# A change to a kernel

A Trainium2 kernel in raw Bass. Each change is traced through the code before it is run; then its result is given, and at the end why.

## The inputs

From the reference program:

~~~python
kernel_name = 'mk_gnn_resnorm_d4_gnn_r64_8f9c4b'
~~~

The reference program's inputs, by name, type and shape:

~~~text
x: float32 [100000, 64]
src: int32 [50000]
dst: int32 [50000]
edge_attr_16: float32 [50000, 16]
edge_attr_64: float32 [50000, 64]
L0_gnn_W_msg: float32 [128, 64]
L0_gnn_b_msg: float32 [64]
L0_gnn_W_upd: float32 [128, 64]
L0_gnn_b_upd: float32 [64]
L0_gnn_gamma: float32 [64]
L0_gnn_beta: float32 [64]
L1_gnn_W: float32 [64, 256]
L1_gnn_W_edge: float32 [16, 256]
L1_gnn_att_src: float32 [4, 64]
L1_gnn_att_dst: float32 [4, 64]
L1_gnn_att_edge: float32 [4, 64]
L1_gnn_bias: float32 [256]
L1_gnn_Wp: float32 [256, 64]
L1_gnn_bp: float32 [64]
L1_gnn_gamma: float32 [64]
L1_gnn_beta: float32 [64]
L2_gnn_Wq: float32 [64, 64]
L2_gnn_bq: float32 [64]
L2_gnn_Wk: float32 [64, 64]
L2_gnn_bk: float32 [64]
L2_gnn_Wv: float32 [64, 64]
L2_gnn_bv: float32 [64]
L2_gnn_We: float32 [16, 64]
L2_gnn_be: float32 [64]
L2_gnn_Wskip: float32 [64, 64]
L2_gnn_bskip: float32 [64]
L2_gnn_Wbeta: float32 [192, 1]
L2_gnn_gamma: float32 [64]
L2_gnn_beta_bn: float32 [64]
L3_gnn_We1: float32 [64, 64]
L3_gnn_be1: float32 [64]
L3_gnn_We2: float32 [64, 64]
L3_gnn_be2: float32 [64]
L3_gnn_Wn: float32 [64, 64]
L3_gnn_bn: float32 [64]
L3_gnn_Wc: float32 [64, 64]
L3_gnn_bc: float32 [64]
L3_gnn_Wo: float32 [64, 64]
L3_gnn_bo: float32 [64]
~~~

## The kernel

This version passes the check below. Parts that the changes do not touch are left out, as marked.

~~~python
from contextlib import ExitStack
import numpy as np
import concourse.bass as bass
from concourse import mybir
from concourse.alu_op_type import AluOpType as ALU
F32 = mybir.dt.float32
I32 = mybir.dt.int32
ACT = mybir.ActivationFunctionType
AX = mybir.AxisListType
N, E, D = 100000, 50000, 64
W = 500
TE = 125
J = W // TE
L = 4
NB = E // W
NQ = NB // 2
H1, H2 = 4, 8
# ... lines 18 to 24 left out
class Chain:
    def __init__(self, *stages):
        self.stages = stages
        self.k = len(stages)
    def at(self, i, lane, stage=None):
        return i * self.k + (FIRST_COUNT[lane] + (self.stages.index(stage) + 1 if stage else 0))
LN_STEPS = ("cen", "sq", "var", "ln", "rstd", "norm")
def ln_names(k):
    return tuple(f"{s}{k}" for s in LN_STEPS)
def program(nc, x, xT, src, dst, ea16T, ea64T, w, out):
    ctx = ExitStack()
    with ctx:
        def sb(name, shape, dt=F32):
# ... lines 38 to 49 left out
        XD, XS, WD, Y, H, SQ = (lanes(n, W) for n in ("XD", "XS", "WD", "Y", "H", "SQ"))
        BIG1, BIG2 = lanes("BIG1", 1024), lanes("BIG2", 1024)
        S = [[b[:, c:c + W] for b in (BIG1[l], BIG2[l]) for c in (0, 512)] for l in range(L)]
        MX = lanes("MX", W + 1)
        RW = lanes("RW", 2 * W)
        MA, MB, MC = (lanes(n, W) for n in ("MA", "MB", "MC"))
        EA, EAS = (lanes(n, W) for n in ("EA", "EAS"))
        TILE, TILEO = (lanes(n, J * 128) for n in ("TILE", "TILEO"))
        ROWS = lanes("ROWS", 2 * J * 128)
        PA = [ctx.enter_context(nc.psum_tensor(f"PA{l}", [128, 512], F32)) for l in range(L)]
        PB = [ctx.enter_context(nc.psum_tensor(f"PB{l}", [128, 512], F32)) for l in range(L)]
# ... lines 61 to 67 left out
        g_sum = mat(128)
        a_src, a_dst, a_self = mat(36), mat(36), mat(36)
        a_edge, a_cnt = mat(36), mat(36)
        w_q, w_k, w_v, w_skip, w_ek, w_ev = (mat(128) for _ in range(6))
# ... lines 72 to 81 left out
        STATD = sb("STATD", [128, 2, NB])
        STATE = sb("STATE", [128, 2, NQ])
        STATF = sb("STATF", [128, 2, NQ])
# ... lines 85 to 107 left out
        CARRY = {n: sem("carry_" + n) for n in ("agg0", "hold1", "mx1", "den1", "eas1", "s10", "s11", "s12", "s13", "hold2",
# ... lines 109 to 114 left out
        class Phase:
            def __init__(self, tag, full, tail, products, *stages):
                self.chain = Chain(*stages)
                self.at, self.k = self.chain.at, self.chain.k
                pe = {n: 1 for n in stages if n[:-1] in ("cen", "var")} | products
                self.begins = [0]
                for n in stages:
                    self.begins.append(self.begins[-1] + (10 * pe[n] + 2 if n in pe else 7))
                self.window = self.begins[-1]
                self.lag = [l * self.window // L for l in range(L)]
                self.full, self.tail = full, tail
                self.s = [sem(f"{tag}_chain{l}") for l in range(L)]
                self.load = [sem(f"{tag}_load{l}") for l in range(L)]
                self.got = [sem(f"{tag}_gather{l}") for l in range(L)]
                self.store = [sem(f"{tag}_store{l}") for l in range(L)]
            def n(self, l):
                return self.full + (l < self.tail)
            def end(self, l):
                return self.at(self.n(l), l)
            def place(self, prev):
                return self.begins[self.chain.stages.index(prev) + 1]
            def weave(self, body, parts):
                runs = [[0, l, late, body(i, l)] for i, l, late in parts]
                for run in runs:
                    run[0] = next(run[3])
                while runs:
                    run = min(runs, key=lambda r: r[0] + self.lag[r[1]] - self.window * r[2])
                    try:
                        run[0] = run[3].send((run[0] + self.lag[run[1]] >= self.window) == run[2])
                    except StopIteration:
                        runs.remove(run)
            def loop(self, eng, body, whole=None):
                self.weave(body, [(0, l, False) for l in range(L)])
                whole = whole or self.full
                with eng.Fori(0, whole - 1) as i:
                    self.weave(body, [(i, l, True) for l in range(L)] + [(i + 1, l, False) for l in range(L)])
                for n in range(whole, self.full + 2):
                    self.weave(body, [(n - 1, l, True) for l in range(L) if n - 1 < self.n(l)] +
                               [(n, l, False) for l in range(L) if n < self.n(l)])
        out_steps = ("outT", "rows")
        elu_steps = ("proj", "elu_e", "elu_l", "elu", "elu_res")
# ... lines 156 to 180 stand in the diff
                   *ssp_names("c"), "cen2", "cb2", "sq2", "var2", "ln2", "rstd2", "norm2", *out_steps)
        P4 = Phase("d3", *nodes, dict(tT=2, cen1=2, outT=1), "tT", "cat", "catu", "lrelu", *ln_names(1),
                   "cen2", "cb2", "sq2", "var2", "ln2", "rstd2", "norm2", *out_steps)
        for P_, n_ in ((P0, 2), (P1, 2), (P2, 2), (PD, 8), (P4, 2)):
            P_.stores, P_.credit = n_, n_
        P3.stores, P3.credit = 2 * J, 0
        block = ctx.enter_context(nc.Block())
        NWDMA_TOTAL = 3 + 4 + 3 * H1 + 3 + H1 + 6 + 6 + 4 + 2 * 16 + 2 * 3
        def pair(i, lane, back=False):
            return (NQ - 1 - lane) - i * L if back else i * L + lane
# ... lines 191 to 206 left out
        def wait_phase_done(eng, P, stores=True):
            for l in range(L):
                eng.wait_ge(P.s[l], P.end(l))
                if stores:
                    eng.wait_ge(P.store[l], 16 * (P.credit + P.stores * P.n(l)))
        NWDMA_TOTAL = 12 * 2 + 3 * H1 + 3 + H1 + 4 + 3 + 4 + 2 * 16 + 2 * 3
        @block.sync
        def _(sp):
# ... lines 215 to 274 left out
            for k, m in enumerate((w_ek, w_ev)):
                for half in range(2):
                    sp.dma_start(m[64 * half + 16:64 * half + 17, HALF[half]],
                                 ROWS[0][0:1, 64 * k:64 * k + 64]).then_inc(bias_row_in, 16)
            sp.wait_ge(bias_row_in, 16 * 4)
            def first_credit(P):
                for l in range(L):
                    sp.sem_inc(P.s[l], FIRST_COUNT[l])
                    if P.credit:
                        sp.sem_inc(P.store[l], 16 * P.credit)
            def waited(P, i, l, stage):
                sp.wait_ge(P.s[l], P.at(i, l, stage))
                sp.nop(nofuse=True)
            def run(P, loads, used, *stores):
# ... lines 289 to 291 left out
                def body(i, l):
                    for stage, act in sorted([(used, more), *stores], key=lambda e: P.place(e[0])):
                        if (yield P.place(stage)):
                            waited(P, i, l, stage)
# ... lines 296 to 301 left out
            def store(P, l, o, a):
                sp.dma_start(o, a).then_inc(P.store[l], 16)
# ... lines 304 to 339 left out
            wait_phase_done(sp, P1)
# ... lines 341 to 346 left out
            def late2(i, l):
                for half, hs in enumerate(HALF):
                    sp.dma_start(S[l][3][hs, :], mask_of(LAST, 64, pair(i, l), half)).then_inc(late_mask[l], 16)
# ... lines 350 to 379 left out
        def _(g):
# ... lines 381 to 430 left out
            def free(P, i, l, stage):
                g.wait_ge(P.s[l], P.at(i, l, stage))
# ... lines 433 to 469 left out
            def scat_map(i, l, value):
                b = pair(i, l)
                g.tensor_copy(RINGI[:, l, 0, 0:J], SCATI[:, bass.ds(b * J, J)]).then_inc(idx_ready, 1)
                g.tensor_copy(RINGV[:, l, :, :], MAPV[:, bass.ds(b * J, J), :]).then_inc(idx_ready, 1)
# ... lines 474 to 481 left out
            with g.Fori(0, NB // L - 1) as i:
                for l in range(L):
                    g.wait_ge(map_moved[l], i * (16 * J) + 16 * J)
                    g.nop(nofuse=True)
                    scat_map(i + 1, l, i * (2 * L) + (done + 2 * L + 2 * (l + 1)))
            for l in range(L):
                g.wait_ge(map_moved[l], 16 * J * (NB // L))
# ... lines 489 to 510 left out
            wait_phase_done(g, P1)
# ... lines 512 to 518 left out
            def scatter3(i, l, value):
                indices(l, 1, SCATI[:, bass.ds(pair(i, l) * J2, J2)], value)
                g.wait_ge(P3.s[l], P3.at(i, l, "rows"))
                g.nop(nofuse=True)
                for h in range(2):
                    for j in range(J):
                        c = (2 * j + h) * D
                        g.indirect_dma_start(out, bass.IndirectOffsetOnAxis(RINGI[:, l, 1, h * J + j:h * J + j + 1], 0),
                                             ROWS[l][0:TE, c:c + D], None, bounds_check=N - 1, oob_is_err=False)\
                            .then_inc(P3.store[l], 16)
            def scattered(l, value):
                g.wait_ge(P3.store[l], value)
# ... lines 531 to 563 left out
        def _(t):
            t.wait_ge(built, 4)
            def after(P, i, l, stage, odd=False):
                t.wait_ge(P.s[l], P.at(i, l, stage))
                if odd:
                    t.nop(nofuse=True)
            def mm(o, a, b, start=True, stop=True):
                return t.matmul(o, a, b, start=start, stop=stop)
            t.wait_ge(starts, 1)
            t.transpose(PA[0][0:1, 0:NB], XS[1][0:NB, W - 1:W], IDN[0:NB, 0:NB]).then_inc(ptr, 1)
            t.wait_ge(starts, 2)
            mm(PA[1][0:NB, 0:1], XS[2][0:1, 0:NB], ONES[0:1, 0:1]).then_inc(ptr, 1)
# ... lines 576 to 599 left out
            for hs in HALF:
                for h in range(H1):
                    mm(PA[2][hs, 0:1], wp[0:64, 64 * h:64 * h + 64], v[f"hb{h}"][0:64, :], start=h == 0,
                       stop=h == H1 - 1)
                mm(PA[2][hs, 1:2], w_e2t[0:64, :], v["m64"][0:64, :])
                mm(PA[2][hs, 2:3], w_o[0:64, :], v["m64"][0:64, :])
                last = mm(PA[3][hs, 0:64], w_oT[0:64, :], CEN[0:64, 0:64])
            last.then_inc(ptr, 1)
            t.wait_ge(derived, 2)
            for k, n_ in enumerate(("t0", "b0", "b1")):
                mm(PB[2][:, k:k + 1], CEN[:, :], v[n_])
            mm(PB[3][:, 0:1], w_oc, v["sp0"]).then_inc(ptr, 1)
            def pe(P, i, l, prev, f):
# ... lines 613 to 618 stand in the diff
                if gathers:
                    t.wait_ge(P.got[l], i * (16 * gathers) + 16 * gathers)
                t.wait_ge(P.s[l], P.at(i, l))
            def turn(o, cols_in):
                for j in range(J):
                    last = t.transpose(o[:, j * TE:(j + 1) * TE], cols_in(j), IDN[0:TE, 0:TE])
                return last
            def sum_mm(o, *pairs):
                for k, (a_, b_) in enumerate(pairs):
                    last = mm(o, a_, b_, start=k == 0, stop=k == len(pairs) - 1)
# ... lines 629 to 636 left out
            def outT(P, i, l, prev, y, pool=PA):
                if (yield P.place(prev)):
                    after(P, i, l, prev, True)
                    back_turn(pool[l], y[l]).then_inc(P.s[l], 1)
            def both_tiles(P, i, l, loads, gathers):
                if (yield 0):
                    fresh(P, i, l, loads, gathers)
                    turn(PA[l], lambda j: TILE[l][0:TE, j * 128:(j + 1) * 128])
                    turn(PB[l], lambda j: TILEO[l][0:TE, j * 128:(j + 1) * 128]).then_inc(P.s[l], 1)
            def layer0(i, l):
                P = P0
                yield from both_tiles(P, i, l, 0, 4 * J)
                yield from pe(P, i, l, "cato", lambda l: sum_mm(PA[l][:, 0:W], (w_msgs, XS[l][:, :]), (w_msgd, XD[l][:, :])))
                yield from pe(P, i, l, "agg1", lambda l: sum_mm(PA[l][:, 0:W], (w_updx, XD[l][:, :]), (w_upda, H[l][:, :])))
                yield from ln_pe(P, i, l, 1, "updrelu", (Y,))
                yield from ln_pe(P, i, l, 2, "res1", (Y,))
                yield from outT(P, i, l, "norm2", Y)
            P0.loop(t, layer0)
            def dense(i, l):
                P = PD
                if (yield 0):
                    fresh(P, i, l, 2, 0)
# ... lines 659 to 670 stand in the diff
            def head(h):
                return B4[0:36, 128 * h:128 * h + 128]
            def layer1(i, l):
                P = P1
                yield from both_tiles(P, i, l, 10, 2 * J)
# ... lines 676 to 695 stand in the diff
                yield from ln_pe(P, i, l, 4, "res3", (H,))
                yield from outT(P, i, l, "norm4", H)
            P1.loop(t, layer1)
            def layer2(i, l):
                P = P2
                yield from both_tiles(P, i, l, 12, 4 * J)
                yield from pe(P, i, l, "own", lambda l: turn(PA[l], lambda j: DTILE[l][0:TE, j * 128:(j + 1) * 128]))
                yield from pe(P, i, l, "hold1", lambda l: mm(PA[l][:, 0:W], w_q, XD[l][:, :]))
                def kv(l):
                    sum_mm(PB[l][:, 0:W], (w_k, XS[l][:, :]), (w_ek, EA[l][:, :]))
                    return sum_mm(PA[l][:, 0:W], (w_v, XS[l][:, :]), (w_ev, EA[l][:, :]))
                yield from pe(P, i, l, "qb", kv)
                yield from pe(P, i, l, "vc", lambda l: mm(PA[l][0:40, 0:W], HSEL[:, :], H[l][:, :]))
                def weights(l):
                    mm(PA[l][:, 0:W], B8[0:40, :], RW[l][0:40, W:2 * W])
                    return mm(PB[l][:, 0:W], B8[0:40, :], RW[l][0:40, 0:W])
                yield from pe(P, i, l, "den1", weights)
# ... lines 713 to 720 stand in the diff
            def x_and_u(l, tile):
                turn(PB[l], lambda j: tile[l][0:TE, j * 256:j * 256 + 128])
                return turn(PA[l], lambda j: tile[l][0:TE, j * 256 + 128:j * 256 + 256])
            t.wait_ge(fin, 1)
            mm(PA[0][:, 0:2], ADD2, SUMS[:, 0:2]).then_inc(bn_done, 1)
            t.wait_ge(fin, 4)
            def dense3(i, l):
                P = P4
                if (yield 0):
                    fresh(P, i, l, 4, 0)
                    x_and_u(l, BIG1).then_inc(P.s[l], 1)
                yield from ln_pe(P, i, l, 1, "lrelu", (XD, XS), PA, PB)
                yield from pe(P, i, l, "norm1", lambda l: mm(PA[l][:, 0:W], CEN[:, :], Y[l][:, :]))
                yield from pe(P, i, l, "sq2", lambda l: mm(PB[l][:, 0:W], AVG[:, :], SQ[l][:, :]))
                yield from outT(P, i, l, "norm2", Y)
            P4.loop(t, dense3)
            def layer3(i, l):
                P = P3
                def linear(prev, pool, weight, y):
                    yield from pe(P, i, l, prev, lambda l: mm(pool[l][:, 0:W], weight, y[l][:, :]))
                if (yield 0):
                    fresh(P, i, l, 8, 2 * J)
# ... lines 743 to 749 stand in the diff
                yield from linear("f1s", PB, w_e2, H)
                yield from linear("f2s", PA, w_n, XD)
                yield from linear("agg1", PB, w_c, XD)
                yield from pe(P, i, l, "cs", lambda l: sum_mm(PA[l][:, 0:W], (w_oc, H[l][:, :]), (CEN[:, :], Y[l][:, :])))
                yield from linear("sq2", PB, AVG[:, :], SQ)
                yield from outT(P, i, l, "norm2", Y)
            P3.loop(t, layer3)
        @block.scalar
        def _(a):
            a.preload_act_table_set("natural_log_exp_and_others")
            def each(P, i, l, prev, o, in_, f, **kw):
                if (yield P.place(prev)):
                    a.wait_ge(P.s[l], P.at(i, l, prev))
                    a.activation(o(l), in_(l), f, **kw).then_inc(P.s[l], 1)
# ... lines 764 to 766 left out
            a.activation(v["sp0"], v["sp0"], ACT.Exp, scale=-1.0).then_inc(bc_steps, 1)
            a.wait_ge(bc_steps, 2)
            a.activation(v["sp0"], v["sp0"], ACT.Ln, bias=1.0).then_inc(bc_steps, 1)
            a.wait_ge(built, 4)
            def on(buf, rows=128):
                return lambda l: buf[l][0:rows, 0:W]
            def ln_act(P, i, l, k, cpool=PB, vpool=PA, bias=0.0):
                yield from each(P, i, l, f"cen{k}", on(SQ), on(cpool), ACT.Square, bias=bias)
                yield from each(P, i, l, f"var{k}", on(SQ), on(vpool), ACT.Ln, bias=v["eps"])
# ... lines 776 to 782 stand in the diff
                yield from ln_act(P, i, l, 2, bias=v["cb0"])
            P0.loop(a, layer0)
            def gate(P, i, l):
# ... lines 786 to 799 stand in the diff
                return pool[l][0:TE, 0:J * 128].rearrange("p (jh c) -> p jh c", c=D)
            def dense(i, l):
                P = PD
                yield from each(P, i, l, "upd", on(Y), on(PA), ACT.Relu, bias=v["bupd"])
                yield from ln_act(P, i, l, 1)
                yield from ln_act(P, i, l, 2, bias=v["cb0"])
# ... lines 806 to 823 stand in the diff
                yield from each(P, i, l, "lcnt", on(SQ, 36), on(SQ, 36), ACT.Exp, scale=-1.0)
                yield from each(P, i, l, "g2", lambda l: RW[l][0:36, :], lambda l: RW[l][0:36, :], ACT.Exp)
                yield from each(P, i, l, "dsum", on(Y, 36), on(Y, 36), ACT.Ln)
                yield from each(P, i, l, "dln", on(Y, 36), on(Y, 36), ACT.Exp, scale=-1.0)
                yield from elu_exp(P, i, l)
# ... lines 829 to 838 stand in the diff
                yield from each(P, i, l, "dw", lambda l: RW[l][0:40, :], lambda l: RW[l][0:40, :], ACT.Exp)
                yield from each(P, i, l, "s1", on(SQ, 40), on(Y, 40), ACT.Ln, bias=v["tiny"][0:40, :])
# ... lines 841 to 848 stand in the diff
            a.wait_ge(fin, 5)
            a.activation(v["bs"], v["bs"], ACT.Exp, scale=-0.5).then_inc(fin, 1)
            def last_ln(P, i, l, bias):
                yield from each(P, i, l, "cen2", on(H), on(PA), ACT.Identity, bias=bias)
                yield from each(P, i, l, "cb2", on(SQ), on(H), ACT.Square)
                yield from each(P, i, l, "var2", on(SQ), on(PB), ACT.Ln, bias=v["eps"])
                yield from each(P, i, l, "ln2", on(SQ), on(SQ), ACT.Exp, scale=-0.5)
            def dense3(i, l):
                yield from ln_act(P4, i, l, 1, PA, PB)
                yield from last_ln(P4, i, l, v["cvec"])
            P4.loop(a, dense3)
            def layer3(i, l):
# ... lines 861 to 867 stand in the diff
                yield from ssp("f1", PA, v["be1"])
                yield from ssp("f2", PB, v["be2"])
                yield from each(P, i, l, "h", on(XS), on(PA), ACT.Identity, bias=v["bn"])
                yield from ssp("c", PB, v["bc"])
                yield from last_ln(P, i, l, v["cb"])
            P3.loop(a, layer3)
        @block.vector
        def _(d):
# ... lines 876 to 908 left out
            for k, o in enumerate((SRCI[:, :], DSTI[:, :], SCATI[:, :], MAPV[:, :, 1])):
                d.wait_ge(ptr, 2 + J * (k + 1))
# ... lines 911 to 922 left out
            d.wait_ge(ptr, 2 + 4 * J + 1)
# ... lines 924 to 932 left out
            link(d.tensor_tensor(v["bproj"], v["bp"], PA[2][:, 0:1], ALU.add))
            link(d.tensor_scalar(v["bproj1"], v["bproj"], 1.0, None, ALU.add))
# ... lines 935 to 940 left out
            d.wait_ge(ptr, 2 + 4 * J + 2)
# ... lines 942 to 945 left out
            def stage(P, i, l, prev, f):
                if (yield P.place(prev)):
                    d.wait_ge(P.s[l], P.at(i, l, prev))
                    f(l).then_inc(P.s[l], 1)
            def scans(P, i, l, prev, me, carry, col, out_, data0, data1, rows, real, op0=ALU.mult, op1=ALU.add,
                      back=False, before=None):
                order = (1, 0) if back else (0, 1)
                step = -1 if back else 1
                for k, b in enumerate(order):
                    rs = rows[b]
                    before_scan = prev if k == 0 else me[0]
                    if not (yield P.place(before_scan)):
                        continue
                    d.wait_ge(P.s[l], P.at(i, l, before_scan))
                    d.wait_ge(CARRY[carry], i * (2 * L) + (carried[carry] + 2 * l + k))
                    if before:
                        c0 = before(l)
                        d.tensor_copy(c0[rs, :], CAR[rs, col:col + 1]).then_inc(P.s[l], 1)
                        d.wait_ge(P.s[l], P.at(i, l, before_names[k]))
                    d.tensor_tensor_scan(out_(l)[rs, ::step], data0(l)[rs, ::step], data1(l)[rs, ::step],
                                         CAR[rs, col:col + 1], op0, op1).then_inc(P.s[l], 1)
                    d.wait_ge(P.s[l], P.at(i, l, me[k]))
                    e = 0 if back else W - 1
                    d.tensor_copy(CAR[real[1 - b], col:col + 1], out_(l)[real[b], e:e + 1]).then_inc(CARRY[carry], 1)
                    if k == 1:
                        d.wait_ge(CARRY[carry], i * (2 * L) + (carried[carry] + 2 * l + 2))
            before_names = ("mc0", "mc1")
            R64 = (slice(0, 64), slice(64, 128))
# ... lines 974 to 981 left out
            def on(buf, rows=128, c0=0):
                return lambda l: buf[l][0:rows, c0:c0 + W]
            def tt(P, i, l, prev, o, a_, b_, op):
                yield from stage(P, i, l, prev, lambda l: d.tensor_tensor(o(l), a_(l), b_(l), op))
# ... lines 986 to 995 left out
            def rows_out(P, i, l):
                if (yield P.place("outT")):
                    if P.credit:
                        d.wait_ge(P.store[l], i * (16 * P.stores) + 16 * P.stores)
                    else:
                        d.wait_ge(rows_free[l], i + 1)
                    d.wait_ge(P.s[l], P.at(i, l, "outT"))
                    d.tensor_copy(ROWS[l][0:TE, 0:J * 128], PA[l][0:TE, 0:J * 128]).then_inc(P.s[l], 1)
            def cat(P, i, l, prev="tT", o=XS):
                yield from stage(P, i, l, prev, lambda l: d.tensor_copy(o[l][:, :], PA[l][:, 0:W]))
# ... lines 1006 to 1008 left out
            def layer0(i, l):
                P = P0
                yield from cat(P, i, l)
                yield from loaded(P, i, l, "relu", 2)
                yield from scans(P, i, l, "relu", ("agg0", "agg1"), "agg0", 0, on(H), on(MA), on(WD), R64, R64)
                yield from ln_dve(P, i, l, 1, Y, ("g0", XD))
                yield from ln_dve(P, i, l, 2, Y, bias="cb0")
                yield from rows_out(P, i, l)
            P0.loop(d, layer0)
# ... lines 1018 to 1024 stand in the diff
                yield from tt(P, i, l, "elu", on(H), on(H), on(res), ALU.add)
            def zclip(P, i, l, pool):
                yield from stage(P, i, l, "z", lambda l: d.tensor_scalar(SQ[l][:, :], pool[l][:, 0:W], -1.0, 40.0, ALU.mult,
                                                                  ALU.min))
            def leaky(P, i, l, prev, buf, slope, rows=128):
                yield from stage(P, i, l, prev, lambda l: d.scalar_tensor_tensor(
                    out=buf[l][0:rows, 0:W], in0=buf[l][0:rows, 0:W], scalar=slope, in1=buf[l][0:rows, 0:W],
                    op0=ALU.mult, op1=ALU.max))
            def dense(i, l):
                P = PD
                yield from ln_dve(P, i, l, 1, Y, ("g0", XD))
                yield from ln_dve(P, i, l, 2, Y, bias="cb0")
                yield from elu(P, i, l, Y)
                yield from ln_dve(P, i, l, 3, H, ("g1", Y))
                yield from ln_dve(P, i, l, 4, H, bias="cb1")
                yield from zclip(P, i, l, PB)
# ... lines 1041 to 1051 stand in the diff
                yield from held(P, i, l, True)
                n = 36
                yield from leaky(P, i, l, "lg", Y, 0.2, n)
                yield from scans(P, i, l, "leaky", ("mx0", "mx1"), "mx1", 2, on(MX), on(MC), on(Y), R4, R4R, ALU.add, ALU.max,
                      back=True, before=lambda l: MX[l][:, W:W + 1])
                yield from tt(P, i, l, "mx1", on(RW, n), on(MX, n, 1), on(MX, n), ALU.subtract)
                yield from tt(P, i, l, "dr", on(RW, n), on(RW, n), on(MC, n), ALU.add)
                yield from tt(P, i, l, "drn", on(RW, n, W), on(Y, n), on(MX, n), ALU.subtract)
                yield from scans(P, i, l, "exp", ("den0", "den1"), "den1", 3, on(H), on(RW), on(RW, 128, W), R4, R4R, back=True)
# ... lines 1061 to 1069 left out
                yield from tt(P, i, l, "sleaky", on(Y, n), on(MX, n), on(SQ, n), ALU.max)
                yield from tt(P, i, l, "mfin", on(RW, n), on(MX, n), on(Y, n), ALU.subtract)
                yield from tt(P, i, l, "g1", on(RW, n, W), on(SQ, n), on(Y, n), ALU.subtract)
                yield from tt(P, i, l, "gexp", on(Y, n), on(H, n), on(RW, n), ALU.mult)
                yield from tt(P, i, l, "dfac", on(Y, n), on(Y, n), on(RW, n, W), ALU.add)
                yield from tt(P, i, l, "drec", on(Y, n), on(Y, n), on(RW, n), ALU.mult)
                for h, prev, pool in ((0, "bf0", PA), (1, "sf0", PB), (2, "bf2", PA), (3, "sf2", PB)):
                    yield from tt(P, i, l, prev, lambda l: S[l][h], lambda l: S[l][h], on(pool), ALU.mult)
# ... lines 1078 to 1084 stand in the diff
                P = P2
                yield from held(P, i, l, False)
                n = 40
                yield from tt(P, i, l, "kv", on(H), on(PB), on(Y), ALU.mult)
                yield from scans(P, i, l, "lg", ("mx0", "mx1"), "mx2", 2, on(MX, 128, 1), on(MC), on(SQ), R8, R8R, ALU.add,
                      ALU.max, before=lambda l: MX[l][:, 0:1])
                yield from tt(P, i, l, "mx1", on(RW, n), on(MX, n), on(MX, n, 1), ALU.subtract)
                yield from tt(P, i, l, "dr", on(RW, n), on(RW, n), on(MC, n), ALU.add)
                yield from tt(P, i, l, "drn", on(RW, n, W), on(SQ, n), on(MX, n, 1), ALU.subtract)
# ... lines 1094 to 1104 left out
                if (yield P.place("outT")):
                    d.wait_ge(P.store[l], i * (16 * P.stores) + 16 * P.stores)
                    d.wait_ge(P.s[l], P.at(i, l, "outT"))
                    d.tensor_copy(ROWS[l][0:TE, :].rearrange("p (jh k c) -> p jh k c", k=2, c=D)[:, :, 1, :],
                                  PA[l][0:TE, 0:J * 128].rearrange("p (jh c) -> p jh c", c=D)).then_inc(P.s[l], 1)
# ... lines 1110 to 1122 left out
            link(d.tensor_scalar(v["mean"], PA[0][:, 0:1], 1.0 / N, None, ALU.mult))
            link(d.tensor_scalar(v["var"], PA[0][:, 1:2], 1.0 / N, None, ALU.mult))
            link(d.tensor_tensor(v["t0"], v["mean"], v["mean"], ALU.mult))
            link(d.tensor_tensor(v["var"], v["var"], v["t0"], ALU.subtract))
            d.sem_inc(fin, 3)
            d.wait_ge(fin, 6)
# ... lines 1129 to 1142 stand in the diff
            P4.loop(d, dense3)
# ... lines 1144 to 1159 stand in the diff
                yield from ssp("f2", PB, "be2", H)
                yield from stage(P, i, l, "hb", lambda l: d.scalar_tensor_tensor(
                    out=XS[l][:, :], in0=H[l][:, :], scalar=-LN2, in1=XS[l][:, :], op0=ALU.add, op1=ALU.mult))
                yield from scans(P, i, l, "msg", ("agg0", "agg1"), "agg3", 1, on(XD), on(MA), on(XS), R64, R64)
                yield from ssp("c", PB, "bc", H)
                yield from tt(P, i, l, "rstd2", on(Y), on(H), on(SQ), ALU.mult)
                yield from rows_out(P, i, l)
# ... lines 1167 to 1199 left out
~~~

## The check

Each version is built for the chip and then run in the instruction-level simulator with its race detector on. The run must end, and the outputs must be finite and agree with the reference within bounds. A version can fail by a data race, a semaphore race, a deadlock, NaN or inf, wrong values, a read of memory that it has not written, or a refusal by the build. The simulator fills memory that was never written with NaN and refuses most reads of bytes that still belong to an earlier tile. The race detector takes semaphore waits and drains, with what follows from them, as order. Queue order serves between TensorE's matmuls and transposes, except in the row-tile case below; on another engine it does not order a compute instruction's write after an earlier compute instruction's read, whatever the distance. It also counts as data races, when nothing orders them, two engines on one PSUM bank and 32-partition quadrant, reads included; two matmuls from different row tiles of one tiling mode into one bank and quadrant; and two Pool instructions in which different Q7 cores both read or both write the same 16 partitions, the cores being counted from each operand's start partition. A wait on an engine's compute instruction covers its earlier compute instructions. Most reads of SBUF or PSUM bytes last written under another tensor's name are refused, padding included.

## Change 1, to the kernel above

~~~diff
--- before.py
+++ after.py
@@ -156,25 +156,26 @@
         gate_steps = ("z", "zc", "ze", "zl", "zg")
         edges, nodes = (NQ // L, NQ % L), (NB // L, NB % L)
         def ssp_names(k):
-            return tuple(k + e for e in ("", "a", "e", "l", "r", "s"))
+            return tuple(k + e for e in ("", "a", "r", "e", "l", "s"))
         P0 = Phase("l0", *edges, dict(tT=2, msg=2, upd=2, outT=1), "tT", "cat", "cato", "msg", "relu", "agg0", "agg1", "upd", "updrelu", *ln_names(1),
                    "res1", *ln_names(2), *out_steps)
         PD = Phase("d1", *nodes, dict(upd=1, outT1=1, proj=1, outT2=1, xr=1, z=1, outT3=1),
-                   "upd", "updrelu", *ln_names(1), "res1", *ln_names(2), "outT1", "rows1",
-                   *elu_steps, *ln_names(3), "res3", *ln_names(4), "outT2", "rows2", "xr", "xrb",
-                   *gate_steps, "u", "outT3", "rows3", "us", "uq")
-        P1 = Phase("l1", *edges, dict(tT=2, logit=3, exp=1, b0=2, b1=2, b2=2, b3=2, esum=2, sself=1, bf0=2, bf2=2, proj=5,
+                   "upd", "updrelu", *ln_names(1), "res1", *ln_names(2), "outT1", "proj", "rows1",
+                   *elu_steps[1:], *ln_names(3), "res3", *ln_names(4), "outT2", "xr", "rows2", "xrb",
+                   *gate_steps, "u", "outT3", "us", "rows3", "uq")
+        P1 = Phase("l1", *edges, dict(tT=2, logit=3, exp=1, b0=1, b1=1, b2=1, b3=1, a0=0, a1=0, a2=0, a3=0, esum=2, sself=1, bf0=1, bf1=0,
+                                      bf2=1, bf3=0, proj=5,
                                       outT=1), "tT", "cat", "own", "hold0", "hold1", "logit", "lg", "leaky", "mc0", "mx0", "mc1",
                    "mx1", "dr", "drn", "dw", "exp", "den0", "den1", "eas0", "eas1", "dx",
-                   *(n + str(h) for h in range(H1) for n in ("b", "wd", "sa", "sb")),
+                   *(n + str(h) for h in range(H1) for n in ("b", "a", "wd", "sa", "sb")),
                    "esum", "lcnt", "rcnt", "emean", "sself", "sadd", "sleaky", "mfin", "g1", "g2", "gexp",
-                   "dfac", "dsum", "dln", "drec", "fac", "bf0", "sf0", "sf1", "bf2", "sf2", "sf3",
+                   "dfac", "dsum", "dln", "drec", "fac", "bf0", "bf1", "sf0", "sf1", "bf2", "bf3", "sf2", "sf3",
                    *elu_steps, *ln_names(3), "res3", *ln_names(4), *out_steps)
         P2 = Phase("l2", *edges, dict(tT=2, dT=1, q=1, kv=4, logit=1, exp=1, b=2, bd=1, xr=1, z=2, outT=2),
-                   "tT", "cat", "own", "dT", "dm", "ds", "dq", "hold0", "hold1", "q", "qb", "kv", "qk", "vc", "logit", "lg",
+                   "tT", "cat", "own", "dT", "dm", "ds", "hold0", "dq", "hold1", "q", "qb", "kv", "qk", "vc", "logit", "lg",
                    "mc0", "mx0", "mc1", "mx1", "dr", "drn", "dw", "exp", "den0", "den1", "b", "wv", "s0", "s1",
-                   "dln", "drec", "bd", "o", "xr", "xrb", *gate_steps, "df", "gd", "u", "um", "us", "uq", "outT",
-                   "rows", "rowsu")
+                   "dln", "drec", "bd", "o", "xr", "xrb", *gate_steps, "df", "gd", "u", "um", "us", "outT",
+                   "rows", "rowsu", "uq")
         P3 = Phase("l3", *edges, dict(tT=2, oT=2, cen1=2, cen3=2, f1=1, f2=1, h=1, c=1, cen2=3, outT=1),
                    "tT", "cat0", "cat1", "catu0", "catu1", "lrelu", "oT", "ocat", "ocatu", "olrelu", *ln_names(1),
                    *ln_names(3), *ssp_names("f1"), *ssp_names("f2"), "h", "hb", "msg", "agg0", "agg1",
@@ -613,6 +614,9 @@
                 if (yield P.place(prev)):
                     after(P, i, l, prev)
                     f(l).then_inc(P.s[l], 1)
+            def pe_next(P, i, l, prev, f):
+                if (yield P.place(prev)):
+                    f(l).then_inc(P.s[l], 1)
             def fresh(P, i, l, loads, gathers):
                 if loads:
                     t.wait_ge(P.load[l], i * (16 * loads) + 16 * loads)
@@ -659,12 +663,12 @@
                     mm(PA[l][:, 0:W], w_updx, XD[l][:, :]).then_inc(P.s[l], 1)
                 yield from ln_pe(P, i, l, 1, "updrelu", (Y,))
                 yield from ln_pe(P, i, l, 2, "res1", (Y,))
-                yield from outT(P, i, l, "norm2", Y)
-                yield from pe(P, i, l, "rows1", lambda l: mm(PA[l][:, 0:W], g_sum, Y[l][:, :]))
+                yield from outT(P, i, l, "norm2", Y, PB)
+                yield from pe_next(P, i, l, "outT1", lambda l: mm(PA[l][:, 0:W], g_sum, Y[l][:, :]))
                 yield from ln_pe(P, i, l, 3, "elu_res", (H,))
                 yield from ln_pe(P, i, l, 4, "res3", (H,))
-                yield from outT(P, i, l, "norm4", H)
-                yield from pe(P, i, l, "rows2", lambda l: mm(PA[l][:, 0:W], w_skip, H[l][:, :]))
+                yield from outT(P, i, l, "norm4", H, PB)
+                yield from pe_next(P, i, l, "outT2", lambda l: mm(PA[l][:, 0:W], w_skip, H[l][:, :]))
                 yield from pe(P, i, l, "xrb", lambda l: mm(PB[l][:, 0:W], w_zx, XS[l][:, :]))
                 yield from outT(P, i, l, "u", Y)
             PD.loop(t, dense)
@@ -676,20 +680,17 @@
                 yield from pe(P, i, l, "hold1", lambda l: sum_mm(PB[l][0:36, 0:W], (a_src, XS[l][:, :]), (a_dst, XD[l][:, :]),
                                                          (a_edge, EA[l][:, :])))
                 for h in range(H1):
-                    def weights(l):
-                        mm(PB[l][:, 0:W], head(h), RW[l][0:36, W:2 * W])
-                        return mm(PA[l][:, 0:W], head(h), RW[l][0:36, 0:W])
-                    yield from pe(P, i, l, "dx" if h == 0 else f"sb{h - 1}", weights)
+                    yield from pe(P, i, l, "dx" if h == 0 else f"sb{h - 1}",
+                                  lambda l: mm(PB[l][:, 0:W], head(h), RW[l][0:36, W:2 * W]))
+                    yield from pe_next(P, i, l, f"b{h}", lambda l: mm(PA[l][:, 0:W], head(h), RW[l][0:36, 0:W]))
                 def loop_edge(l):
                     mm(PA[l][0:36, 0:W], a_edge, EAS[l][:, :])
                     return mm(PB[l][0:36, 0:W], a_cnt, EAS[l][:, :])
                 yield from pe(P, i, l, "sb3", loop_edge)
                 yield from pe(P, i, l, "emean", lambda l: mm(PA[l][0:36, 0:W], a_self, XD[l][:, :]))
                 for h, prev in ((0, "fac"), (2, "sf1")):
-                    def factors(l):
-                        mm(PA[l][:, 0:W], head(h), Y[l][0:36, :])
-                        return mm(PB[l][:, 0:W], head(h + 1), Y[l][0:36, :])
-                    yield from pe(P, i, l, prev, factors)
+                    yield from pe(P, i, l, prev, lambda l: mm(PA[l][:, 0:W], head(h), Y[l][0:36, :]))
+                    yield from pe_next(P, i, l, f"bf{h}", lambda l: mm(PB[l][:, 0:W], head(h + 1), Y[l][0:36, :]))
                 yield from pe(P, i, l, "sf3", lambda l: sum_mm(PA[l][:, 0:W], *((g_h[h], S[l][h]) for h in range(H1)),
                                                         (g_sum, XD[l][:, :])))
                 yield from ln_pe(P, i, l, 3, "elu_res", (H,))
@@ -713,8 +714,8 @@
                 yield from pe(P, i, l, "drec", lambda l: mm(PA[l][:, 0:W], B8[0:40, :], SQ[l][0:40, :]))
                 yield from pe(P, i, l, "o", lambda l: mm(PB[l][:, 0:W], w_skip, XD[l][:, :]))
                 yield from pe(P, i, l, "xrb", lambda l: sum_mm(PA[l][:, 0:W], (w_zx, XS[l][:, :]), (w_zo, S[l][0])))
-                if (yield P.place("uq")):
-                    after(P, i, l, "uq", True)
+                if (yield P.place("um")):
+                    after(P, i, l, "um", True)
                     back_turn(PA[l], XD[l])
                     back_turn(PB[l], Y[l]).then_inc(P.s[l], 1)
             P2.loop(t, layer2)
@@ -743,7 +744,7 @@
                     for h, pool in enumerate((PA, PB)):
                         last = turn(pool[l], lambda j: BIG1[l][0:TE, (2 * j + h) * 2 * D:(2 * j + h + 1) * 2 * D])
                     last.then_inc(P.s[l], 1)
-                yield from pe(P, i, l, "lrelu", lambda l: x_and_u(l, BIG2))
+                yield from pe(P, i, l, "catu1", lambda l: x_and_u(l, BIG2))
                 yield from ln_pe(P, i, l, 1, "olrelu", (XD, XS), PA, PB)
                 yield from ln_pe(P, i, l, 3, "norm1", (Y, H), PA, PB)
                 yield from linear("norm3", PA, w_e1, MB)
@@ -776,7 +777,7 @@
                 yield from each(P, i, l, f"ln{k}", on(SQ), on(SQ), ACT.Exp, scale=-0.5)
             def layer0(i, l):
                 P = P0
-                yield from each(P, i, l, "cat", on(XD), on(PB), ACT.Copy)
+                yield from each(P, i, l, "tT", on(XD), on(PB), ACT.Copy)
                 yield from each(P, i, l, "msg", on(WD), on(PA), ACT.Relu, bias=v["bmsg"])
                 yield from each(P, i, l, "upd", on(Y), on(PA), ACT.Relu, bias=v["bupd"])
                 yield from ln_act(P, i, l, 1)
@@ -786,14 +787,13 @@
                 yield from each(P, i, l, "zc", on(SQ), on(SQ), ACT.Exp)
                 yield from each(P, i, l, "ze", on(SQ), on(SQ), ACT.Ln, bias=1.0)
                 yield from each(P, i, l, "zl", on(SQ), on(SQ), ACT.Exp, scale=-1.0)
-            def sums(P, i, l, st, buf, *stages):
-                for k, prev, f in zip(range(2), stages, (ACT.Copy, ACT.Square)):
-                    if (yield P.place(prev)):
-                        a.wait_ge(P.s[l], P.at(i, l, prev))
-                        a.activation(WD[l][:, :], buf[l][:, :], f, accum_out=st[:, k, bass.ds(pair(i, l), 1)])\
-                            .then_inc(P.s[l], 1)
-            def elu_exp(P, i, l):
-                yield from each(P, i, l, "proj", on(SQ), on(PA), ACT.Exp, bias=v["bproj"])
+            def sum_of(P, i, l, st, k, buf, prev):
+                if (yield P.place(prev)):
+                    a.wait_ge(P.s[l], P.at(i, l, prev))
+                    a.activation(WD[l][:, :], buf[l][:, :], (ACT.Copy, ACT.Square)[k],
+                                 accum_out=st[:, k, bass.ds(pair(i, l), 1)]).then_inc(P.s[l], 1)
+            def elu_exp(P, i, l, prev="proj"):
+                yield from each(P, i, l, prev, on(SQ), on(PA), ACT.Exp, bias=v["bproj"])
             def xu_rows(l, k):
                 return ROWS[l][0:TE, :].rearrange("p (jh k c) -> p jh k c", k=2, c=D)[:, :, k, :]
             def tile_rows(pool, l):
@@ -806,18 +806,20 @@
                 if (yield P.place("outT1")):
                     a.wait_ge(P.store[l], i * (16 * P.stores) + 16 * P.stores)
                     a.wait_ge(P.s[l], P.at(i, l, "outT1"))
-                    a.activation(TILE[l][0:TE, :], PA[l][0:TE, 0:J * 128], ACT.Copy).then_inc(P.s[l], 1)
-                yield from elu_exp(P, i, l)
+                    a.activation(TILE[l][0:TE, :], PB[l][0:TE, 0:J * 128], ACT.Copy).then_inc(P.s[l], 1)
+                yield from elu_exp(P, i, l, "rows1")
                 yield from ln_act(P, i, l, 3)
                 yield from ln_act(P, i, l, 4, bias=v["cb1"])
-                yield from each(P, i, l, "outT2", lambda l: xu_rows(l, 1), lambda l: tile_rows(PA, l), ACT.Copy)
-                yield from each(P, i, l, "xr", on(XS), on(PA), ACT.Identity, bias=v["bskip"])
+                yield from each(P, i, l, "outT2", lambda l: xu_rows(l, 1), lambda l: tile_rows(PB, l), ACT.Copy)
+                yield from each(P, i, l, "rows2", on(XS), on(PA), ACT.Identity, bias=v["bskip"])
                 yield from gate(P, i, l)
-                yield from each(P, i, l, "outT3", lambda l: xu_rows(l, 0), lambda l: tile_rows(PA, l), ACT.Copy)
-                yield from sums(P, i, l, STATD, Y, "rows3", "us")
+                yield from sum_of(P, i, l, STATD, 0, Y, "u")
+                yield from each(P, i, l, "us", lambda l: xu_rows(l, 0), lambda l: tile_rows(PA, l), ACT.Copy)
+                yield from sum_of(P, i, l, STATD, 1, Y, "rows3")
             PD.loop(a, dense)
             def layer1(i, l):
                 P = P1
+                yield from each(P, i, l, "tT", on(XS), on(PA), ACT.Copy)
                 yield from each(P, i, l, "logit", on(Y, 36), on(PB, 36), ACT.Copy)
                 yield from each(P, i, l, "dw", lambda l: RW[l][0:36, :], lambda l: RW[l][0:36, :], ACT.Exp)
                 yield from each(P, i, l, "esum", on(SQ, 36), on(PB, 36), ACT.Ln)
@@ -829,10 +831,16 @@
                 yield from each(P, i, l, "elu_e", on(H), on(PA), ACT.Identity, bias=v["bproj1"])
                 yield from ln_act(P, i, l, 3)
                 yield from ln_act(P, i, l, 4, bias=v["cb1"])
+                if (yield P.place("outT")):
+                    a.wait_ge(P.store[l], i * (16 * P.stores) + 16 * P.stores)
+                yield from each(P, i, l, "outT", lambda l: ROWS[l][0:TE, 0:J * 128], lambda l: PA[l][0:TE, 0:J * 128],
+                                ACT.Copy)
             P1.loop(a, layer1)
             def layer2(i, l):
                 P = P2
-                yield from sums(P, i, l, STATF, Y, "dm", "ds")
+                yield from each(P, i, l, "tT", on(XS), on(PA), ACT.Copy)
+                yield from sum_of(P, i, l, STATF, 0, Y, "dm")
+                yield from sum_of(P, i, l, STATF, 1, Y, "hold0")
                 yield from each(P, i, l, "q", on(Y), on(PA), ACT.Identity, bias=v["bq"])
                 yield from each(P, i, l, "qk", on(WD), on(PA), ACT.Copy)
                 yield from each(P, i, l, "logit", on(SQ, 40), on(PA, 40), ACT.Copy, scale=float(H2) ** -0.5)
@@ -841,8 +849,11 @@
                 yield from each(P, i, l, "dln", on(SQ, 40), on(SQ, 40), ACT.Exp, scale=-1.0)
                 yield from each(P, i, l, "xr", on(XS), on(PB), ACT.Identity, bias=v["bskip"])
                 yield from gate(P, i, l)
-                yield from sums(P, i, l, STATE, SQ, "um", "us")
-                yield from each(P, i, l, "rows", lambda l: xu_rows(l, 0), lambda l: tile_rows(PB, l), ACT.Copy)
+                yield from sum_of(P, i, l, STATE, 0, SQ, "um")
+                if (yield P.place("outT")):
+                    a.wait_ge(P.store[l], i * (16 * P.stores) + 16 * P.stores)
+                yield from each(P, i, l, "outT", lambda l: xu_rows(l, 0), lambda l: tile_rows(PB, l), ACT.Copy)
+                yield from sum_of(P, i, l, STATE, 1, SQ, "rowsu")
             P2.loop(a, layer2)
             a.wait_ge(fin, 4)
             a.activation(v["bs"], v["var"], ACT.Ln, bias=v["eps"]).then_inc(fin, 1)
@@ -861,7 +872,7 @@
                 P = P3
                 def ssp(k, pool, bias):
                     yield from each(P, i, l, k, on(SQ), on(pool), ACT.Abs, bias=bias)
-                    yield from each(P, i, l, f"{k}a", on(SQ), on(SQ), ACT.Exp, scale=-1.0)
+                    yield from each(P, i, l, f"{k}r", on(SQ), on(SQ), ACT.Exp, scale=-1.0)
                     yield from each(P, i, l, f"{k}e", on(SQ), on(SQ), ACT.Ln, bias=1.0)
                 yield from ln_act(P, i, l, 1, PA, PB)
                 yield from ln_act(P, i, l, 3, PA, PB)
@@ -1018,7 +1029,7 @@
             handed_on("agg0")
             def elu(P, i, l, res, linear=True):
                 if linear:
-                    yield from stage(P, i, l, "elu_e", lambda l: d.tensor_scalar(H[l][:, :], PA[l][:, 0:W], v["bproj1"],
+                    yield from stage(P, i, l, "rows1", lambda l: d.tensor_scalar(H[l][:, :], PA[l][:, 0:W], v["bproj1"],
                                                                                  None, ALU.add))
                 yield from stage(P, i, l, "elu_l", lambda l: d.scalar_tensor_tensor(
                     out=H[l][:, :], in0=SQ[l][:, :], scalar=1.0, in1=H[l][:, :], op0=ALU.min, op1=ALU.max))
@@ -1041,11 +1052,10 @@
                 yield from tt(P, i, l, "zg", on(Y), on(SQ), on(XS), ALU.mult)
             PD.loop(d, dense)
             def held(P, i, l, back):
-                yield from cat(P, i, l)
-                yield from tt(P, i, l, "cat", on(H), on(PB), on(MB), ALU.mult)
+                yield from tt(P, i, l, "tT", on(H), on(PB), on(MB), ALU.mult)
                 if not back:
                     yield from tt(P, i, l, "dT", on(Y), on(PA), lambda l: S[l][2], ALU.mult)
-                yield from scans(P, i, l, "own" if back else "dq", ("hold0", "hold1"), "hold1" if back else "hold2", 1, on(XD), on(MA), on(H),
+                yield from scans(P, i, l, "own" if back else "dm", ("hold0", "hold1"), "hold1" if back else "hold2", 1, on(XD), on(MA), on(H),
                       R64, R64, back=back)
             def layer1(i, l):
                 P = P1
@@ -1078,7 +1088,6 @@
                 yield from elu(P, i, l, XD, linear=False)
                 yield from ln_dve(P, i, l, 3, H, ("g1", XD))
                 yield from ln_dve(P, i, l, 4, H, bias="cb1")
-                yield from rows_out(P, i, l)
             P1.loop(d, layer1)
             handed_on("hold1", "mx1", "den1", "eas1", "s10", "s11", "s12", "s13")
             def layer2(i, l):
@@ -1129,14 +1138,14 @@
             link(d.tensor_tensor(v["bs"], v["bs"], v["g2"], ALU.mult))
             link(d.tensor_tensor(v["t0"], v["mean"], v["bs"], ALU.mult))
             link(d.tensor_tensor(v["bt"], v["b2"], v["t0"], ALU.subtract))
-            def x_and_u(P, i, l, turned, copied, scaled, x_, u_):
+            def x_and_u(P, i, l, turned, scaled, x_, u_):
                 yield from cat(P, i, l, turned, x_)
-                yield from stage(P, i, l, copied, lambda l: d.tensor_scalar(u_[l][:, :], PB[l][:, 0:W], v["bs"], v["bt"],
+                yield from stage(P, i, l, turned, lambda l: d.tensor_scalar(u_[l][:, :], PB[l][:, 0:W], v["bs"], v["bt"],
                                                                      ALU.mult, ALU.add))
                 yield from leaky(P, i, l, scaled, u_, 0.01)
             def dense3(i, l):
                 P = P4
-                yield from x_and_u(P, i, l, "tT", "cat", "catu", XD, XS)
+                yield from x_and_u(P, i, l, "tT", "catu", XD, XS)
                 yield from ln_dve(P, i, l, 1, Y, pool=PA)
                 yield from tt(P, i, l, "rstd2", on(Y), on(H), on(SQ), ALU.mult)
                 yield from rows_out(P, i, l)
@@ -1144,16 +1153,16 @@
             def layer3(i, l):
                 P = P3
                 def ssp(k, pool, bias, o):
-                    yield from stage(P, i, l, f"{k}l", lambda l: d.tensor_scalar(o[l][:, :], pool[l][:, 0:W], v[bias], 0.0,
+                    yield from stage(P, i, l, k, lambda l: d.tensor_scalar(o[l][:, :], pool[l][:, 0:W], v[bias], 0.0,
                                                                           ALU.add, ALU.max))
-                    yield from tt(P, i, l, f"{k}r", on(o), on(o), on(SQ), ALU.add)
-                for h, prev, pool in ((0, "tT", PA), (1, "cat0", PB)):
-                    yield from stage(P, i, l, prev, lambda l: d.tensor_copy(XD[l][R64[h], :], pool[l][64:128, 0:W]))
-                for h, prev, pool in ((0, "cat1", PA), (1, "catu0", PB)):
-                    yield from stage(P, i, l, prev, lambda l: d.tensor_scalar(
+                    yield from tt(P, i, l, f"{k}l", on(o), on(o), on(SQ), ALU.add)
+                for h, pool in enumerate((PA, PB)):
+                    yield from stage(P, i, l, "tT", lambda l: d.tensor_copy(XD[l][R64[h], :], pool[l][64:128, 0:W]))
+                for h, pool in enumerate((PA, PB)):
+                    yield from stage(P, i, l, "tT", lambda l: d.tensor_scalar(
                         XS[l][R64[h], :], pool[l][0:64, 0:W], v["bs"][0:64, :], v["bt"][0:64, :], ALU.mult, ALU.add))
                 yield from leaky(P, i, l, "catu1", XS, 0.01)
-                yield from x_and_u(P, i, l, "oT", "ocat", "ocatu", Y, H)
+                yield from x_and_u(P, i, l, "oT", "ocatu", Y, H)
                 yield from ln_dve(P, i, l, 1, XD, pool=PA)
                 yield from ln_dve(P, i, l, 3, Y, pool=PA)
                 yield from ssp("f1", PA, "be1", H)
~~~

### Trace

Step 1, the hunks in order.
1. Stage lists: `ssp_names`, PD, P1 and P2 are reordered, with new names a0..a3, bf1 and bf3. Chain counts on `P.s[l]` move.
2. `pe_next`: a matmul step without a wait, incrementing `P.s[l]`.
3. PD on TensorE: outT1/outT2 go to PB; the proj and xr matmuls follow by `pe_next` into PA.
4. P1 on TensorE: weights and factors are split in two steps (PB/PA).
5. P2 on TensorE: the final turns wait on "um".
6. P3 on TensorE: `x_and_u` waits on "catu1".
7. ScalarE P0: the PB copy waits on "tT".
8. `sums` becomes `sum_of`; `elu_exp` gets a `prev`.
9. ScalarE PD: TILE from PB, elu_exp at "rows1", copies from PB, the sums rearranged.
10. ScalarE P1/P2: the XS copy moves here, as does the P1 row copy to ROWS.
11. ScalarE `ssp`: Exp waits on `{k}r`.
12. VectorE: the linear half of `elu` waits on "rows1"; `held` loses `cat`; `rows_out` leaves P1; `x_and_u` and `ssp` wait earlier.

Step 2, the counting rule. `at` gives `i * self.k + FIRST_COUNT[lane] + index + 1`, and each step adds 1. When two engines wait for the same count c, both add 1, in either order, so only c+2 proves both are done. The question for each pair is whether anyone waits at c+1.

Step 3, P0. VectorE `cat` and the ScalarE copy both wait "tT" (index 0, count base+1). They read PA and PB, which are different tensors, and write XS and XD. TensorE next waits "cato", base+3, which needs both. At i = 0, at a middle trip and on the last trip only i*k moves. No printed line waits at "cat", so this pair is sound.

Step 4, PD up to rows1. TensorE: `outT(P, i, l, "norm2", Y, PB)` raises the count to outT1, c. Then `pe_next(P, i, l, "outT1", ...)` writes PA with no wait and adds 1. ScalarE waits outT1, copies PB to TILE and adds 1. "rows1" is c+2 and needs both. Is PA free for the proj matmul? Its previous reader is LN2 work, finished before "norm2", which the outT on the same queue waited for. The banks differ (PA written, PB read), so no collision arises here. The former "proj" waiter now waits "rows1".

Step 5, PD at rows1. ScalarE:
`yield from elu_exp(P, i, l, "rows1")`, whose body is `each(P, i, l, prev, on(SQ), on(PA), ACT.Exp, bias=v["bproj"])`. It waits `P.s[l] >= at(i, l, "rows1")` and reads PA[l], 128 partitions, columns 0:500.
VectorE in PD calls `elu(P, i, l, Y)`, so `linear=True`:
`stage(P, i, l, "rows1", lambda l: d.tensor_scalar(H[l][:, :], PA[l][:, 0:W], v["bproj1"], ...` waits for the same count and reads the same 128 partitions and columns of PA[l].
The counts: rows1 = r; both engines may start at r; each adds 1; the following `elu_l` wait is r+2. The arithmetic is right, since elu_e is r+1 and elu_l r+2, and no printed line waits at r+1.
The memory is the question. PA[l] is `[128, 512]` F32, 2 KiB per partition, one bank. The outputs SQ and H differ, but both inputs are this bank in all four quadrants. The Trainium skill's PSUM page states that ScalarE read with VectorE read on one bank and quadrant raises the collision error and corrupts the reads. The check counts reads too.

Step 6, does anything else order the two reads? Before the change VectorE waited "elu_e", the increment of the ScalarE Exp itself. That wait is gone. VectorE's preceding PD work is LN2, before outT1; ScalarE's is the TILE copy, which precedes r. Neither engine waits for anything the other does after r: `each` and `stage` print exactly one wait apiece. At i = 0, lane 0, both are released by the same r; at a middle trip and the last trip likewise, with i*k added. The placement in `weave` only sorts the issue order within each engine. Nothing closes the suspicion, so it is a finding.

Step 7, the rest of PD. outT2 goes to PB and xr to PA; ScalarE reads PB at "outT2" and PA at "rows2", which is outT2+2. The following gate waits "xrb". At "u", TensorE's outT3 writes PA and ScalarE's `sum_of` reads Y in SBUF; "us" is u+2. The Square waits "rows3" and reuses WD on the same engine after a semaphore wait that covers the earlier write. These hold.

Step 8, P1. `weights` is split: b then a. The printed factors loop has VectorE at "bf0" reading PA while TensorE writes PB, and "sf0" is bf0+2, requiring both. The lines that consume `b{h}` are left out, so that spot is not judged. ScalarE's "tT" copy reads PA while VectorE reads PB. The ROWS copy waits the store count `i * (16 * P.stores) + 16 * P.stores`, as `rows_out` did.

Step 9, P2. ScalarE's first sum and VectorE's first scan both wait "dm"; "hold0" is dm+2. Then the second sum and the second scan both go at hold0, and "hold1" is hold0+2. At "um", `sum_of` and the TensorE turns both start; "outT" is um+2. At "outT" ScalarE reads PB and VectorE PA, writing k=0 and k=1 columns of ROWS, which are disjoint bytes. "rowsu" is outT+2, then the Square. The printed counts agree.

Step 10, P3. The four VectorE copies at "tT" are on one engine. TensorE's oT waits "catu1", after all four, so PA and PB have been read out; leaky takes the other increment, and "oT" is catu1+2. In `ssp`, ScalarE `each(P, i, l, k, on(SQ), on(pool), ACT.Abs, ...)` waits `k`, and VectorE `stage(P, i, l, k, ... pool[l][:, 0:W] ...)` waits `k` too. With k = "f1" both read PA[l]; with "f2" and "c" both read PB[l]. Their increments give f1a and f1r, and Exp waits f1r, so the count is sound, but the bank is shared exactly as in Step 5.

Step 11, weighing. The chain counts printed come out even, and no new operand looks illegal. The faults are unordered ScalarE and VectorE reads of one PSUM bank: in PD at "rows1" for every lane and trip, and again in P3's three `ssp` calls. No wait separates them on any schedule, and PD's is the earlier one found. The forecast is a data race reported as a PSUM bank conflict on PA in the PD phase.

Verdict before the run: it fails with a data race (chance of passing: 6 in 100).

### Result

The version failed with a data race.

~~~text
PsumBankConflict: PSUM bank conflict (core 0): Activation READ(PA0) and the earlier DVE READ(PA0) both use PSUM bank 0, partitions 0-31, and nothing orders them: the earlier instruction is DVE instruction #512 and engine Activation is only synchronized with DVE instructions through #511.
Prior Instruction I-12227 : DVE TensorScalarPtr wait:S[d1_chain0]>=19 out=[dt.float32@H0_set:[[500, 128], [1, 500]]] in=[dt.float32@PA0_set:[[512, 128], [1, 500]], dt.float32@VEC_set+43:[[44, 128], [1, 1]]] op0=AluOpType.add reverse0=False op1=AluOpType.bypass reverse1=False apply_transpose=False is_tensor_scalar_addr=False is_scalar_tensor_tensor=False is_tensor_tensor_scan=False negate_second_output=False  update:S[d1_chain0]++1
Current Instruction I-9286 : ACT Activation wait:S[d1_chain0]>=19 out=[dt.float32@SQ0_set:[[500, 128], [1, 500]]] in=[dt.float32@PA0_set:[[512, 128], [1, 500]], dt.float32@VEC_set+26:[[44, 128], [1, 1]], 1, 0] func=ActivationFunctionType.Exp  update:S[d1_chain0]++1
~~~

## Trying a fix

Step 5 found it: DVE #512 (I-12227) and ACT I-9286 both wait `S[d1_chain0]>=19`, the count of "rows1", and read PA0, bank 0. VectorE must count the Exp first, at "elu_e"; in P3's `ssp` (Step 10), the Abs, at `{k}a`, which also suffices for Exp.

~~~diff
--- before.py
+++ after.py
@@ -873,5 +873,5 @@
                 def ssp(k, pool, bias):
                     yield from each(P, i, l, k, on(SQ), on(pool), ACT.Abs, bias=bias)
-                    yield from each(P, i, l, f"{k}r", on(SQ), on(SQ), ACT.Exp, scale=-1.0)
+                    yield from each(P, i, l, f"{k}a", on(SQ), on(SQ), ACT.Exp, scale=-1.0)
                     yield from each(P, i, l, f"{k}e", on(SQ), on(SQ), ACT.Ln, bias=1.0)
                 yield from ln_act(P, i, l, 1, PA, PB)
@@ -1030,5 +1030,5 @@
             def elu(P, i, l, res, linear=True):
                 if linear:
-                    yield from stage(P, i, l, "rows1", lambda l: d.tensor_scalar(H[l][:, :], PA[l][:, 0:W], v["bproj1"],
+                    yield from stage(P, i, l, "elu_e", lambda l: d.tensor_scalar(H[l][:, :], PA[l][:, 0:W], v["bproj1"],
                                                                                  None, ALU.add))
                 yield from stage(P, i, l, "elu_l", lambda l: d.scalar_tensor_tensor(
@@ -1154,5 +1154,5 @@
                 P = P3
                 def ssp(k, pool, bias, o):
-                    yield from stage(P, i, l, k, lambda l: d.tensor_scalar(o[l][:, :], pool[l][:, 0:W], v[bias], 0.0,
+                    yield from stage(P, i, l, f"{k}a", lambda l: d.tensor_scalar(o[l][:, :], pool[l][:, 0:W], v[bias], 0.0,
                                                                           ALU.add, ALU.max))
                     yield from tt(P, i, l, f"{k}l", on(o), on(o), on(SQ), ALU.add)
~~~

Each VectorE read of the bank now counts the ScalarE read before it. In PD, Exp gives "elu_e" and VectorE gives "elu_l". In `ssp`, Exp (SQ only) and VectorE (PSUM) both start at `{k}a`; two increments reach `{k}e`, which Ln awaits, so totals stay unchanged. The risk is a second fault in P1 or P2 where consumers are left out; the printed counts there agree, so passing is likely. Chance of passing: 85 in 100.

The patched version passed the check.

The pass confirms that ordering the shared-bank reads cures PD's fault; the patched version was not run on a chip. The "must" of the try is too strong: in PD, ScalarE could have counted VectorE's read instead, since either order separates the two. It gives up VectorE's overlap with PD's Exp and with `ssp`'s Abs, but in `ssp` VectorE may still run beside the Exp. The failing run stopped before showing `ssp`'s fault, and no run tested the `ssp` edits alone.

## Why change 1 failed

The deciding rule stands in the check and on the Trainium skill's PSUM page: two engines on one bank and quadrant conflict unless something orders them, reads included. Before the change, VectorE's waits for "elu_e" in PD and `f"{k}l"` in `ssp` protected these lines. A chip could return wrong data where the two reads overlap, and here one semaphore value releases both. This kernel on a chip: not run.

The trace in hindsight. Step 5 decided it and Step 6 closed it.

Step 7 is false in "The following gate waits "xrb"": the TensorE matmul `w_zx` into PB waits "xrb", while `zclip` waits "z" and the ScalarE gate starts at "zc". The verdict does not depend on it.

Step 10's second fault, in P3's `ssp`, follows from the code; no run showed it, and the patched version does not have it.

Step 4 rested partly on left-out LN lines. Step 8 left the `b{h}` consumers unjudged; the patched version passed with those hunks unchanged, which settles that doubt for the check.

To carry over. When a change lets two engines wait for the same chain count, check that each wait that relies on either step covers both increments, that neither step writes bytes that the other reads or writes, and that, unless something else orders them, the two steps do not touch the same PSUM bank and quadrant, even when both only read it.
